# A change to a kernel

A Trainium2 kernel in raw Bass. Each change is traced through the code before it is run; then its result is given, and at the end why.

## The inputs

From the reference program:

~~~python
kernel_name = 'mk_audio_tower_d1_tok_audfeat2048_r4_64c16b'
~~~

The reference program's inputs, by name, type and shape:

~~~text
x: float32 [64, 96, 512]
L0_attn_Wq: float32 [2048, 512]
L0_attn_Wk: float32 [512, 512]
L0_attn_Wv: float32 [512, 512]
L0_attn_Wo: float32 [512, 2048]
L0_attn_qn_w: float32 [128]
L0_attn_kn_w: float32 [128]
L0_ffn_w1: float32 [1408, 512]
L0_ffn_w2: float32 [1408, 512]
L0_ffn_w3: float32 [512, 1408]
~~~

## The kernel

This version passes the check below. Parts that the changes do not touch are left out, as marked.

~~~python
import numpy as np
import concourse.bass as bass
from concourse import mybir
from contextlib import ExitStack
FP32 = mybir.dt.float32
F32R = mybir.dt.float32r
F16 = mybir.dt.float16
I32 = mybir.dt.int32
ALU = mybir.AluOpType
ACT = mybir.ActivationFunctionType
AX = mybir.AxisListType
MAX_OP = bass.bass_isa.ReduceOp.max
ADD_OP = bass.bass_isa.ReduceOp.add
B, CH, T = 64, 32, 512
P = 128
# ... lines 16 to 18 left out
STEPS = GB * NT
DMA = 16
START = 1
TOK_SCALE = float(np.float32(1.0 / np.sqrt(np.sqrt(32.0)))) ** 2
D = 512
KD = D // P
HEADS, KV, HD = 16, 4, 128
FF = 1408
# ... lines 27 to 30 left out
A_CHUNK, F_CHUNK = 1024, FF
# ... lines 32 to 36 left out
WO_LATE = range(14, 20)
TERNARY_LATE = (10, 11)
class Weights:
    def __init__(self, sb, sem):
        self.attn = sb("attn_slots", [P, (A_CHUNKS + 1) * A_CHUNK])
        self.ffn = sb("ffn_w", [P, FFN_W], F16)
        self.raw_ffn = sb("raw_ffn", [P, F_CHUNK])
        self.ident = sb("ident", [P, P])
        self.scale = sb("w_scale", [P, 4])
# ... lines 46 to 48 left out
        self.halves = self.attn[:, :].bitcast(F16)
        self.chain, self.thr_set = sem("w_chain"), sem("w_thr_set")
        self.a_hi, self.a_scaled, self.a_lo = sem("w_a_hi"), sem("w_a_scaled"), sem("w_a_lo")
# ... lines 52 to 54 left out
    def part_of(self, c):
        return [lo <= c * A_CHUNK < hi for lo, hi in ATTN_PARTS].index(True)
    def ffn_raw(self, c):
        return self.other_raw.get(c, self.raw_ffn[:, :])
    def ffn_raw_in(self, c):
        if c in IN_SPLIT:
            return self.f_in[1], DMA * (IN_SPLIT.index(c) + 1)
        if c in IN_OTHER:
            return self.f_in[2], DMA * (IN_OTHER.index(c) + 1)
# ... lines 64 to 77 stand in the diff
        dve.wait_ge(*self.ffn_raw_in(c))
        dve.wait_ge(self.thr_set, 2 if c < 2 * KD else 4)
        nc.vector.tensor_scalar(self.ternary(c), self.ffn_raw(c), self.nthr[:, c // KD:c // KD + 1], None, ALU.is_lt
                                ).then_inc(self.f_below, 1)
    def above(self, nc, dve, c):
        dve.wait_ge(self.f_below, c + 1)
        nc.vector.scalar_tensor_tensor(self.ternary(c), self.ffn_raw(c), self.thr[:, c // KD:c // KD + 1],
                                       self.ternary(c), ALU.is_gt, ALU.subtract).then_inc(self.f_done, 1)
    def raw(self, c):
        return self.attn[:, (c + 1) * A_CHUNK:(c + 2) * A_CHUNK]
    def half(self, at, n, low):
        c, off = divmod(at, A_CHUNK)
        start = (2 * c + low) * A_CHUNK + off
        return self.halves[:, start:start + n]
    def hi(self, at, n):
        return self.half(at, n, 0)
    def lo(self, at, n):
        return self.half(at, n, 1)
    def ternary(self, c):
        return self.ffn[:, c * F_CHUNK:(c + 1) * F_CHUNK]
# ... lines 98 to 121 left out
NB, NV, NE, NS, NO = 3, 2, 3 * GB, 3, 2
class TokenTiles:
    def __init__(self, sb):
# ... lines 125 to 129 left out
        VT = {0: sb("v_t0", [P, NT, P])}
        for of in ("q", "k"):
# ... lines 132 to 147 left out
def token_attention(nc, block, sem, tiles, W, rows1, qk_raw, vt, h1, tables_in, norm_in, mask_in, ident_in, w_attn,
                    w_ffn):
    with ExitStack() as ctx:
# ... lines 151 to 159 left out
        S = [pb(f"score_rows{n}") for n in range(NS)]
        ST = [pb(f"score_cols{n}") for n in range(3)]
        OUT = [pb(f"tok_out{n}") for n in range(NO)]
# ... lines 163 to 208 left out
        def _(sp):
# ... lines 210 to 215 left out
            def stack(g):
# ... lines 217 to 220 left out
                high, low = split_high(g).bitcast(FP32), split_low(g).bitcast(FP32)
                sp.dma_start(QP[p][0:3 * CH:3, :, :].bitcast(FP32), high[:, 0, :]).then_inc(done, DMA)
                sp.dma_start(KP[p][0:3 * CH:3, :, :].bitcast(FP32), high[:, 1, :]).then_inc(done, DMA)
                sp.dma_start(QP[p][1:3 * CH:3, :, :].bitcast(FP32), high[:, 0, :]).then_inc(done, DMA)
                sp.dma_start(KP[p][2:3 * CH:3, :, :].bitcast(FP32), high[:, 1, :]).then_inc(done, DMA)
                sp.wait_ge(lo_done, g + 1)
                sp.dma_start(QP[p][2:3 * CH:3, :, :].bitcast(FP32), low[:, 0, :]).then_inc(done, DMA)
                sp.dma_start(KP[p][1:3 * CH:3, :, :].bitcast(FP32), low[:, 1, :]).then_inc(done, DMA)
# ... lines 229 to 240 left out
            def load_attn(c):
                if c >= NA:
                    sp.wait_ge(a_stat, c - NA + 1)
                sp.dma_start(W.raw(c), w_attn[:, c * A_CHUNK:(c + 1) * A_CHUNK]).then_inc(a_in[c % NA], DMA)
# ... lines 245 to 258 left out
            def store_h(g):
                sp.wait_ge(h_done, g + 1)
                sp.dma_start(h1[g * P:(g + 1) * P, :], out[:, :]).then_inc(h_out, DMA)
# ... lines 262 to 304 left out
        def _(pool):
# ... lines 306 to 309 left out
            def sum_pair(g, b):
# ... lines 311 to 313 left out
                first = (STEPS * g + b) % NE
                second = (STEPS * g + GB + b) % NE
                nc.gpsimd.tensor_tensor(SUM[:, b, :], E[:, first, :], E[:, second, :], ALU.add).then_inc(summed, 1)
            def sum_third(g, b):
# ... lines 318 to 320 left out
                nc.gpsimd.tensor_tensor(SUM[:, b, :], SUM[:, b, :], E[:, third, :], ALU.add).then_inc(summed, 1)
            for g in range(3):
                lower(g)
            for g in range(NG):
                for c in A_CONVERTED[g][:1]:
                    W.attn_low(nc, pool, c)
                for b in range(GB):
                    sum_pair(g, b)
                if g == NG - 1:
                    rows1.low(nc, pool, 0)
# ... lines 331 to 333 left out
                for c in A_CONVERTED[g][1:2]:
                    W.attn_low(nc, pool, c)
                if g + 3 < NG:
                    lower(g + 3)
                for c in A_CONVERTED[g][2:]:
                    W.attn_low(nc, pool, c)
# ... lines 340 to 347 stand in the diff
                act.wait_ge(qk_in[g % 2], DMA * (g // 2 + 1))
                if g == 2:
                    act.wait_ge(stacked[0], copies(0))
                elif g > 2:
                    act.wait_ge(stacked[(g - 1) % 2], copies(g - 1))
                nc.scalar.copy(split_high(g), split_raw(g)).then_inc(hi_done, 1)
            def exps(g, u):
# ... lines 355 to 367 left out
                nc.scalar.activation(E[:, n % NE, :], ST[n % 3][:, :], ACT.Exp, scale=TOK_SCALE).then_inc(exp_done, 1)
            def bound_attn(c):
                act.wait_ge(a_in[c % NA], DMA * (c // NA + 1))
                nc.scalar.activation(W.attn[:, 0:A_CHUNK], W.raw(c), ACT.Abs, accum_out=bound[:, c:c + 1]
# ... lines 372 to 380 left out
            for g in range(NG):
                for u in range(2, STEPS + 2):
# ... lines 383 to 388 left out
                    for at, chunks, what in ((A_MEASURE_AT, A_MEASURED[g], bound_attn),
                                             (F_MEASURE_AT, F_MEASURED[g], sum_ffn),
                                             (CONVERT_AT, A_CONVERTED[g], lambda c: W.attn_high(nc, act, c))):
                        now = sorted(at[:len(chunks)])
                        if u in now:
# ... lines 394 to 401 stand in the diff
                n = ring["row", g, k]
                dve.wait_ge(s_full, n + 1)
                nc.vector.reduce_max(row_max[:, g % 2, k:k + 1], S[n % NS][:, :], AX.X).then_inc(s_free, 1)
            def take_transposed(g):
# ... lines 406 to 411 left out
                nc.vector.scalar_tensor_tensor(max_lo[:, :], S[n % NS][0:STEPS, 0:P], -1.0, max_hi[:, :].bitcast(FP32),
                                               ALU.mult, ALU.subtract).then_inc(s_free, 1)
# ... lines 414 to 435 left out
            def threshold(lo, hi):
                nc.vector.tensor_scalar(thr[:, lo:hi], gamma[:, lo:hi], 0.5 / (FF * D), 0.5 * GAMMA_EPS,
                                        ALU.mult, ALU.add).then_inc(thr_set, 1)
                nc.vector.tensor_scalar(nthr[:, lo:hi], gamma[:, lo:hi], -0.5 / (FF * D), -0.5 * GAMMA_EPS,
                                        ALU.mult, ALU.add).then_inc(thr_set, 1)
            def take_folded():
# ... lines 442 to 444 left out
                nc.vector.tensor_reduce(gamma[:, 0:2], S[n % NS][:, P:P + 2 * KD].rearrange("p (m k) -> p m k", k=KD),
                                        AX.X, ALU.add).then_inc(s_free, 1)
# ... lines 447 to 451 left out
            def scales():
# ... lines 453 to 461 left out
                nc.vector.tensor_scalar(W.scale[:, :], tmp[:, :], 2.0 ** 10, None, ALU.mult).then_inc(chain, 2)
            def take_last_sum():
                n = ring["last_sum", 0]
                dve.wait_ge(s_full, n + 1)
                nc.vector.tensor_reduce(gamma[:, 2:3], S[n % NS][:, 0:KD], AX.X, ALU.add).then_inc(s_free, 1)
                dve.wait_ge(s_free, n + 1)
                threshold(2, 3)
            def unscales():
                dve.wait_ge(chain, SCALED)
                nc.vector.tensor_tensor(tmp[:, :], W.scale[:, :], W.scale[:, :], ALU.mult).then_inc(chain, 1)
# ... lines 472 to 530 left out
        def _(pe):
# ... lines 532 to 555 left out
            def weigh(g, i):
# ... lines 557 to 561 left out
                for b in range(GB):
                    last = nc.tensor.matmul(OUT[g % NO][b * CH:(b + 1) * CH, :], VT[g % NV][:, i, b * CH:(b + 1) * CH],
                                            E[:, (STEPS * g + GB * i + b) % NE, :], start=(i == 0), stop=(i == NT - 1))
                last.then_inc(out_done, 1)
            def total(g):
# ... lines 567 to 571 left out
                for i in range(DEPTH[g] + 1, NT):
                    for b in range(GB):
                        last = nc.tensor.matmul(bank[b * CH:(b + 1) * CH, :], ones[:, 0:CH],
                                                E[:, (STEPS * g + GB * i + b) % NE, :], start=False, stop=(i == NT - 1))
                last.then_inc(s_full, 1)
# ... lines 577 to 627 left out
TOK = 64 * 32
NTT = TOK // P
SEQ = 32
BT = P // SEQ
# ... lines 632 to 639 left out
        self.mask = sb("mask", [P, SEQ])
        self.minus_half = sb("minus_half", [P, HEADS])
        self.h_ln, self.h_res, self.xn = sb("h_ln", [P, D]), sb("h_res", [P, D]), sb("xn", [P, D])
# ... lines 643 to 652 left out
        self.rope = sb("roped", [P, 1 + KV, D])
        self.rope_hr = sb("roped_hi_rows", [P, 1 + KV, D], F16)
        self.rope_lr = sb("roped_lo_rows", [P, 1 + KV, D], F16)
        late = sb("x2n_tanh_hidden", [P, 3 * D])
        self.late_raw = late[:, 0:F_CHUNK]
        self.x2n, self.th, self.hid = (late[:, n * D:(n + 1) * D] for n in range(3))
        self.kh, self.kl = (sb(name, [P, KV, P], F16) for name in ("k_hi", "k_lo"))
        self.qh, self.ql = (sb(name, [P, KV, G, P], F16) for name in ("q_hi", "q_lo"))
        self.v = sb("v", [P, KV * HD])
        self.sm, self.sd, self.pr = (sb(name, [P, HEADS, SEQ]) for name in ("scores", "scores_less_max", "probs"))
        self.mx, self.den, self.rden = (sb(name, [P, HEADS]) for name in ("row_maxima", "row_sums", "row_sums_inv"))
        self.pT = sb("probs_t", [P, KV, G * SEQ])
        self.ch, self.cl = sb("ctx_hi", [P, HEADS, P], F16), sb("ctx_lo", [P, HEADS, P], F16)
        self.h2 = sb("h2", [P, D])
        self.x2hr, self.x2lr = sb("x2_hi_rows", [P, D], F16), sb("x2_lo_rows", [P, D], F16)
        self.x2h, self.x2l = sb("x2_hi", [P, KD, P], F16), sb("x2_lo", [P, KD, P], F16)
        self.hh, self.hl = sb("hidden_hi", [P, KF, P], F16), sb("hidden_lo", [P, KF, P], F16)
        self.o_tile = sb("out_tile", [P, D])
class Rows:
    def __init__(self, tiles, sem):
        self.tiles = tiles
        self.h_ln, self.xn = tiles.h_ln, tiles.xn
# ... lines 675 to 682 left out
    def load(self, sp, n, rows):
        if not isinstance(n, int) or n > 0:
            sp.wait_ge(self.done[0], n)
        sp.dma_start(self.h_ln[:, :], rows).then_inc(self.ln_in, DMA)
    def load_constants(self, sp, tables_in, norm_in, mask_in):
        sp.dma_start(self.tiles.tables[:, :, :], tables_in).then_inc(self.const_in, DMA)
        sp.dma_start(self.tiles.norm_w[:, :, :], norm_in).then_inc(self.const_in, DMA)
        sp.dma_start(self.tiles.mask[:, :], mask_in).then_inc(self.const_in, DMA)
# ... lines 691 to 697 left out
    def scale_tables(self, nc, dve):
# ... lines 699 to 708 left out
        nc.vector.tensor_scalar(peak[:, :], peak[:, :], 1.0, 1e-30, ALU.add, ALU.max).then_inc(self.gain_set, 1)
        nc.vector.tensor_scalar(trough[:, :], trough[:, :], -1.0, -1.0, ALU.mult, ALU.add).then_inc(self.gain_set, 1)
# ... lines 711 to 726 left out
    def stats_of(self, nc, dve, n, m, src):
        stats, mv, var = self.tiles.stats, self.tiles.mv, self.tiles.var
        if m == 0:
            dve.wait_ge(self.ln_in, DMA * (n + 1))
        nc.vector.bn_stats(stats[:, m, :], src[:, :]).then_inc(self.own[m], 1)
        dve.wait_ge(self.own[m], 3 * n + 1)
        dve.sem_inc(self.own[m], 1)
        nc.vector.bn_aggr(mv[:, m, :], stats[:, m, :]).then_inc(self.own[m], 1)
        dve.wait_ge(self.own[m], 3 * n + 3)
        nc.vector.tensor_scalar(var[:, m, :], mv[:, m, 1:2], LN_EPS, X_SCALE ** -2, ALU.add, ALU.mult
                                ).then_inc(self.var_done[m], 1)
    def inv_std(self, nc, pool, n, m):
        pool.wait_ge(self.var_done[m], n + 1)
        nc.gpsimd.tensor_tensor(self.tiles.rstd[:, m, :], self.tiles.var[:, m, :], self.tiles.minus_half[:, 0:1], ALU.pow
                                ).then_inc(self.rstd_done[m], 1)
    def apply(self, nc, dve, n, m, src, dst):
        dve.wait_ge(self.rstd_done[m], n + 1)
        nc.vector.tensor_scalar(dst[:, :], src[:, :], self.tiles.mv[:, m, 0:1], self.tiles.rstd[:, m, :],
                                ALU.subtract, ALU.mult).then_inc(self.done[m], 1)
    def high(self, nc, act, n):
        act.wait_ge(self.done[0], n + 1)
        nc.scalar.copy(self.tiles.xhr[:, :], self.xn[:, :]).then_inc(self.x_hi, 1)
    def low(self, nc, pool, n):
        pool.wait_ge(self.x_hi, n + 1)
        nc.gpsimd.tensor_tensor(self.tiles.xlr[:, :], self.xn[:, :], self.tiles.xhr[:, :], ALU.subtract
                                ).then_inc(self.x_lo, 1)
def blocks(nc, block, sem, tiles, W, rows1, banks_read, h1, out):
    with ExitStack() as ctx:
# ... lines 755 to 762 left out
        tables, mask, minus_half = tiles.tables, tiles.mask, tiles.minus_half
        h_ln, h_res, xn, xh, xl = tiles.h_ln, tiles.h_res, tiles.xn, tiles.xh, tiles.xl
        ss, ms, rr, sq, ra, rb, rope = tiles.ss, tiles.ms, tiles.rr, tiles.sq, tiles.ra, tiles.rb, tiles.rope
        rope_hr, rope_lr, kh, kl, qh, ql = tiles.rope_hr, tiles.rope_lr, tiles.kh, tiles.kl, tiles.qh, tiles.ql
        v, sm, sd, pr = tiles.v, tiles.sm, tiles.sd, tiles.pr
        mx, den, rden, pT, ch, cl, h2 = tiles.mx, tiles.den, tiles.rden, tiles.pT, tiles.ch, tiles.cl, tiles.h2
        x2n, x2hr, x2lr, x2h, x2l = tiles.x2n, tiles.x2hr, tiles.x2lr, tiles.x2h, tiles.x2l
        th, hid, hh, hl, o_tile = tiles.th, tiles.hid, tiles.hh, tiles.hl, tiles.o_tile
        ident = W.ident
        out_done, res_in, ln1, ln2 = sem("b_out_done"), rows1.res_in, rows1.done[0], rows1.done[1]
# ... lines 773 to 777 left out
        r_hi, r_lo, k_turned, q_turned = sem("b_r_hi"), sem("b_r_lo"), sem("b_k_turned"), sem("b_q_turned")
        rms_q = sem("b_rms_q")
        scored, masked, sub, exped, probs = (sem("b_scored"), sem("b_masked"), sem("b_sub"), sem("b_exped"),
                                             sem("b_probs"))
        soft = sem("b_soft")
        taken, pt_out, pv, c_hi, c_lo = sem("b_taken"), sem("b_pt_out"), sem("b_pv"), sem("b_c_hi"), sem("b_c_lo")
        o_sum, h2_done = sem("b_o_sum"), sem("b_h2_done")
        x2_turned, x2_hi, x2_lo = sem("b_x2_turned"), sem("b_x2_hi"), sem("b_x2_lo")
# ... lines 786 to 788 left out
        NPROJ = 2 + KV
        FG = [range(0, 4), range(4, 8), range(8, KF)]
        NF = len(FG)
        V_CHUNKS = O_AT // A_CHUNK
        FIRST_BANK = (PROJ[0], FB[2], FB[3], PROJ[0], PROJ[1], TR[1])
        BANK = (PROJ[0], TR[1], FB[2], FB[3], PROJ[0], PROJ[1])
        DOWN_FIRST = FG[2][0]
        def bank_of(n, c):
# ... lines 797 to 804 stand in the diff
            return ap.unsqueeze(at).to_broadcast(shape)
        def context(tile, b):
            return tile[:, :, b * SEQ:(b + 1) * SEQ]
        def weighed(b):
            return FB[b][:, :].rearrange("p (u t) -> p u t", t=SEQ)
        @block.sync
        def _(sp):
            def turn_high(n, c):
                sp.wait_ge(r_hi, 5 * n + c + 1)
                if c == 0:
                    sp.wait_ge(scored, n)
                    sp.dma_start(kh[:, :, :], rope_hr[:, c, :], transpose=True).then_inc(k_turned, DMA)
                else:
                    sp.wait_ge(scored, n)
                    sp.dma_start(qh[:, c - 1, :, :], rope_hr[:, c, :], transpose=True).then_inc(q_turned, DMA)
            def turn_low(n, c):
                sp.wait_ge(r_lo, 5 * n + c + 1)
                if c == 0:
                    sp.dma_start(kl[:, :, :], rope_lr[:, c, :], transpose=True).then_inc(k_turned, DMA)
                else:
                    sp.dma_start(ql[:, c - 1, :, :], rope_lr[:, c, :], transpose=True).then_inc(q_turned, DMA)
            def turn_x2_high(n):
                sp.wait_ge(x2_hi, n + 1)
                sp.dma_start(x2h[:, :, :], x2hr[:, :], transpose=True).then_inc(x2_turned, DMA)
            def turn_x2_low(n):
                sp.wait_ge(x2_lo, n + 1)
# ... lines 831 to 838 stand in the diff
                if ffn:
                    turn_x2_high(n - 1)
# ... lines 841 to 865 stand in the diff
        @block.gpsimd
        def _(pool):
            def rope_sum(n, c):
                pool.wait_ge(roped_b, 5 * n + c + 1)
                nc.gpsimd.tensor_tensor(rope[:, c, :], ra[c % 2][:, :], rb[c % 2][:, :], ALU.add).then_inc(added, 1)
            def scale_k(n):
                pool.wait_ge(mean_sq, 3 * n + 1)
                nc.gpsimd.tensor_tensor(rr[:, 0:G], ms[:, 0:G], minus_half[:, 0:G], ALU.pow).then_inc(rms, 1)
                pool.wait_ge(added, 5 * n + 1)
                pool.wait_ge(rms, n + 1)
                view = rope[:, 0, :].rearrange("p (h d) -> p h d", d=HD)
                nc.gpsimd.tensor_tensor(view, view, bcast(rr[:, 0:G], [P, G, HD], 2), ALU.mult).then_inc(k_ready, 1)
            def rope_low(n, c):
                pool.wait_ge(r_hi, 5 * n + c + 1)
                nc.gpsimd.tensor_tensor(rope_lr[:, c, :], rope[:, c, :], rope_hr[:, c, :], ALU.subtract
                                        ).then_inc(r_lo, 1)
            def inv_rms_q(n, first_c, end_c):
                pool.wait_ge(mean_sq, 3 * n + (2 if first_c == 1 else 3))
# ... lines 884 to 922 stand in the diff
        def _(act):
            def square(n, c):
                act.wait_ge(proj, NPROJ * n + c + 1)
                if not (isinstance(n, int) and 5 * n + c < 2):
                    act.wait_ge(ssum, 5 * n + c - 1)
                nc.scalar.activation(sq[c % 2][:, :], bank_of(n, c), ACT.Square).then_inc(squared, 1)
            def tanh(n, f):
                w = len(FG[f]) * P
                act.wait_ge(f1, 2 * NF * n + 2 * f + 1)
                act.wait_ge(gated, NF * n + f + START)
                nc.scalar.activation(th[:, 0:w], FB[2 * (f % 2)][:, 0:w], ACT.Tanh, scale=0.5 / X_SCALE
                                     ).then_inc(tanhed, 1)
            def hidden_hi(n, f):
                tiles = FG[f]
                act.wait_ge(gated, NF * n + f + 1 + START)
                nc.scalar.mul(hh[:, tiles[0]:tiles[-1] + 1, :].rearrange("p k t -> p (k t)"),
                              hid[:, 0:len(tiles) * P], 2.0 ** -6).then_inc(hid_hi, 1)
            def rope_high(n, c):
                if c == 0:
                    act.wait_ge(k_ready, n + 1)
                else:
                    act.wait_ge(added, 5 * n + c + 1)
                nc.scalar.copy(rope_hr[:, c, :], rope[:, c, :]).then_inc(r_hi, 1)
# ... lines 946 to 1009 stand in the diff
                w = 2 if c == 0 else 0
                y = bank_of(n, c).rearrange("p (h d) -> p h d", d=HD)
                a = ra[c % 2][:, :].rearrange("p (h d) -> p h d", d=HD)
                b = rb[c % 2][:, :].rearrange("p (h d) -> p h d", d=HD)
                half = HD // 2
                nc.vector.tensor_tensor(a, y, bcast(tables[:, w, :], [P, G, HD], 1), ALU.mult).then_inc(roped_a, 1)
                nc.vector.tensor_tensor(b[:, :, 0:half], y[:, :, half:HD],
                                        bcast(tables[:, w + 1, 0:half], [P, G, half], 1), ALU.mult
                                        ).then_inc(roped_a, 1)
# ... lines 1019 to 1024 stand in the diff
                    dve.wait_ge(ssum, 5 * n + 1)
                    nc.vector.scalar_tensor_tensor(ms[:, 0:G], ss[:, 0:G], 1.0 / HD, bcast(W.eps_k[:, 0], [P, G], 1),
                                                   ALU.mult, ALU.add).then_inc(mean_sq, 1)
                if c == 1:
# ... lines 1029 to 1034 stand in the diff
                nc.vector.scalar_tensor_tensor(ms[:, of], ss[:, of], W.eps_q[:, :],
                                               bcast(tiles.q_gain[:, 0], [P, G * (end_c - first_c)], 1), ALU.add, ALU.mult
                                               ).then_inc(mean_sq, 1)
            def gate(n, f):
                w = len(FG[f]) * P
                dve.wait_ge(tanhed, NF * n + f + 1)
                dve.wait_ge(f1, 2 * NF * n + 2 * f + 2)
                nc.vector.scalar_tensor_tensor(hid[:, 0:w], th[:, 0:w], 1.0, FB[2 * (f % 2) + 1][:, 0:w],
                                               ALU.add, ALU.mult).then_inc(gated, 1)
            def hidden_lo(n, f):
                tiles = FG[f]
                dve.wait_ge(hid_hi, NF * n + f + 1)
                nc.vector.scalar_tensor_tensor(
                    hl[:, tiles[0]:tiles[-1] + 1, :].rearrange("p k t -> p (k t)"), hid[:, 0:len(tiles) * P], 2.0 ** -6,
                    hh[:, tiles[0]:tiles[-1] + 1, :].rearrange("p k t -> p (k t)"), ALU.mult, ALU.subtract
                ).then_inc(hid_lo, 1)
                dve.wait_ge(hid_lo, NF * n + f + 1)
            def context_lo(n, b):
                dve.wait_ge(c_hi, BT * n + b + 1)
# ... lines 1054 to 1085 stand in the diff
                    ins.then_inc(soft, 1)
                    dve.wait_ge(soft, 6 * n + step[0])
                if attn:
# ... lines 1089 to 1100 stand in the diff
                if ffn:
                    gate(n - 1, 2)
                if attn:
                    dve.wait_ge(exped, n + 1)
                    link(nc.vector.tensor_reduce(den[:, :], pr[:, :, :], AX.X, ALU.add))
                    link(nc.vector.reciprocal(rden[:, :], den[:, :]))
                    link(nc.vector.tensor_tensor(pr[:, :, :], pr[:, :, :], bcast(rden[:, :], [P, HEADS, SEQ], 2),
                                                 ALU.mult))
                    nc.vector.transpose(pT[:, :, :].rearrange("p h q -> p (h q)"),
# ... lines 1110 to 1130 stand in the diff
                    dve.wait_ge(res_in, DMA * (n + 1))
                    nc.vector.scalar_tensor_tensor(h2[:, :], PROJ[1][:, :], W.o_unscale[:, :], h_res[:, :], ALU.mult,
                                                   ALU.add).then_inc(h2_done, 1)
                    dve.wait_ge(h2_done, n + 1)
                    rows1.stats_of(nc, dve, n, 1, h2)
            over_tiles(dve, body)
        @block.tensor
        def _(pe):
# ... lines 1139 to 1144 left out
            def project(n, c):
                first = isinstance(n, int) and n == 0
                if c == 0:
                    pe.wait_ge(x_turned, 2 * DMA * (n + 1))
                if first and c == 0:
                    pe.wait_ge(W.a_lo, V_CHUNKS)
                if first and c == 3:
# ... lines 1152 to 1155 left out
                if not first:
# ... lines 1157 to 1161 left out
                    if c in (2, 3):
                        pe.wait_ge(c_lo, BT * n)
# ... lines 1164 to 1174 left out
            def gate_products(n, f, m):
                if f == 0 and m == 0:
                    pe.wait_ge(x2_turned, 2 * DMA * (n + 1))
                    pe.wait_ge(c_hi, KV * (n + 1))
                    pe.wait_ge(c_lo, KV * (n + 1))
# ... lines 1180 to 1192 left out
            def scores(n):
# ... lines 1194 to 1197 left out
                pe.wait_ge(k_turned, 2 * DMA * (n + 1))
                pe.wait_ge(q_turned, 2 * KV * DMA * (n + 1))
# ... lines 1200 to 1206 left out
                ins.then_inc(scored, 1)
# ... lines 1208 to 1221 left out
            def weigh_values(n, ffn):
# ... lines 1223 to 1231 left out
                ins.then_inc(pv, 1)
            def output_products(n):
                first = isinstance(n, int) and n == 0
# ... lines 1235 to 1238 left out
                pe.wait_ge(c_hi, BT * (n + 1))
                for k in range(HEADS):
                    at = O_AT + k * D
                    if first:
                        pe.wait_ge(W.a_lo, at // A_CHUNK + 1)
                    nc.tensor.matmul(PROJ[1][:, :], ch[:, k, :], W.hi(at, D), start=(k == 0), stop=False)
                    nc.tensor.matmul(PROJ[1][:, :], ch[:, k, :], W.lo(at, D), start=False, stop=False)
                pe.wait_ge(c_lo, BT * (n + 1))
                for k in range(HEADS):
                    at = O_AT + k * D
                    ins = nc.tensor.matmul(PROJ[1][:, :], cl[:, k, :], W.hi(at, D), start=False, stop=(k == HEADS - 1))
                ins.then_inc(o_sum, 1)
            project(0, 0)
            project(0, 1)
            def body(n, attn, ffn):
                last = isinstance(n, int) and n + 1 >= NTT
                if attn:
                    for c in range(2, NPROJ):
                        project(n, c)
                if ffn:
                    for f in (0, 1):
                        for m in range(2):
                            gate_products(n - 1, f, m)
                if attn:
                    scores(n)
                if ffn:
                    for m in range(2):
                        gate_products(n - 1, 2, m)
                if attn and not last:
# ... lines 1268 to 1279 stand in the diff
                    pe.wait_ge(W.f_done, F_CHUNKS)
            over_tiles(pe, body)
def program(nc, qk, vt, w_attn, w_ffn, tables, norm_w, mask, ident, out):
    h1 = nc.dram_tensor("h1_rows", (TOK, D), FP32, kind="Internal").ap()
    with ExitStack() as ctx:
# ... lines 1285 to 1288 left out
        W = Weights(sb_in(ctx), sem)
# ... lines 1290 to 1292 left out
        W.other_raw = {c: tokens.qk[:, :, :].rearrange("p s t -> p (s t)")[:, 0:F_CHUNK] for c in IN_SPLIT}
        W.other_raw[IN_OTHER[0]] = W.ffn[:, :].bitcast(FP32)[:, 5 * F_CHUNK:6 * F_CHUNK]
        W.other_raw[IN_OTHER[1]] = rest.late_raw
        rows1 = Rows(rest, sem)
        block = ctx.enter_context(nc.Block())
        banks_read = token_attention(nc, block, sem, tokens, W, rows1, qk, vt, h1, tables, norm_w, mask, ident, w_attn,
                                     w_ffn)
        blocks(nc, block, sem, rest, W, rows1, banks_read, h1, out)
_OUTS = [((B, CH, T), "float32")]
def _constants():
# ... lines 1303 to 1309 left out
    mask = np.where(np.arange(SEQ)[None, :] <= t, 0.0, -1e30).astype(np.float32)
    return rotary.astype(np.float32), mask, np.eye(P, dtype=np.float32)
def _tiled(w):
    return w.reshape(-1, P, w.shape[1]).transpose(1, 0, 2).reshape(P, -1)
def kernel(**inputs):
# ... lines 1315 to 1317 left out
    rotary, mask, ident = _constants()
# ... lines 1319 to 1340 left out
~~~

## The check

Each version is built for the chip and then run in the instruction-level simulator with its race detector on. The run must end, and the outputs must be finite and agree with the reference within bounds. A version can fail by a data race, a semaphore race, a deadlock, NaN or inf, wrong values, a read of memory that it has not written, or a refusal by the build. The simulator fills memory that was never written with NaN and refuses most reads of bytes that still belong to an earlier tile.

## Change 1, to the kernel above

~~~diff
--- before.py
+++ after.py
@@ -64,14 +64,14 @@
         return self.f_in[0], DMA * (IN_RAW.index(c) + 1)
     def attn_high(self, nc, act, c):
         act.wait_ge(self.chain, SCALED)
+        scale = self.scale[:, self.part_of(c):self.part_of(c) + 1]
+        nc.scalar.activation(self.raw(c), self.raw(c), ACT.Copy, scale=scale).then_inc(self.a_scaled, 1)
+        act.wait_ge(self.a_scaled, c + 1)
         if c > 0:
             act.wait_ge(self.a_lo, c)
-        scale = self.scale[:, self.part_of(c):self.part_of(c) + 1]
-        nc.scalar.activation(self.hi(c * A_CHUNK, A_CHUNK), self.raw(c), ACT.Copy, scale=scale).then_inc(self.a_hi, 1)
-        nc.scalar.activation(self.raw(c), self.raw(c), ACT.Copy, scale=scale).then_inc(self.a_scaled, 1)
+        nc.scalar.copy(self.hi(c * A_CHUNK, A_CHUNK), self.raw(c)).then_inc(self.a_hi, 1)
     def attn_low(self, nc, pool, c):
         pool.wait_ge(self.a_hi, c + 1)
-        pool.wait_ge(self.a_scaled, c + 1)
         nc.gpsimd.tensor_tensor(self.lo(c * A_CHUNK, A_CHUNK), self.raw(c), self.hi(c * A_CHUNK, A_CHUNK), ALU.subtract
                                 ).then_inc(self.a_lo, 1)
     def below(self, nc, dve, c):
@@ -340,8 +340,7 @@
                 if g == NG - 2:
                     pool.wait_ge(rows1.const_set, 1)
                     rows1.inv_std(nc, pool, 0, 0)
-            for c in WO_LATE[:2]:
-                W.attn_low(nc, pool, c)
+            W.attn_low(nc, pool, WO_LATE[0])
         @block.scalar
         def _(act):
             def raise_(g):
@@ -394,8 +393,7 @@
                             what(chunks[now.index(u)])
                     if (g, u) == (NG - 1, 5):
                         rows1.high(nc, act, 0)
-            for c in WO_LATE[:2]:
-                W.attn_high(nc, act, c)
+            W.attn_high(nc, act, WO_LATE[0])
         @block.vector
         def _(dve):
             def maximum(g, k):
@@ -797,8 +795,9 @@
             return (FIRST_BANK if isinstance(n, int) and n == 0 else BANK)[c][:, :]
         def over_tiles(eng, body):
             body(0, True, False)
-            with eng.Fori(1, NTT - 1) as n:
+            with eng.Fori(1, NTT - 2) as n:
                 body(n, True, True)
+            body(NTT - 2, True, True)
             body(NTT - 1, True, True)
             body(NTT, False, True)
         def bcast(ap, shape, at):
@@ -831,8 +830,7 @@
                 sp.dma_start(x2l[:, :, :], x2lr[:, :], transpose=True).then_inc(x2_turned, DMA)
             def body(n, attn, ffn):
                 more = attn and not (isinstance(n, int) and n + 1 >= NTT)
-                if more:
-                    rows1.load(sp, n + 1, h1[(n + 1) * P:(n + 2) * P, :])
+                two_more = more and not (isinstance(n, int) and n + 2 >= NTT)
                 if attn:
                     sp.wait_ge(h2_done, n)
                     sp.dma_start(h_res[:, :], h1[bass.ds(n * P, P), :]).then_inc(res_in, DMA)
@@ -841,25 +839,29 @@
                     turn_x2_low(n - 1)
                 if attn:
                     turn_high(n, 2)
+                    if not ffn:
+                        turn_low(n, 1)
+                    turn_high(n, 3)
                     turn_low(n, 2)
-                    turn_high(n, 3)
                     turn_high(n, 4)
                     turn_low(n, 3)
                     turn_low(n, 4)
                 if more:
                     rows1.turn(sp, n + 1)
+                if two_more:
+                    rows1.load(sp, n + 2, h1[(n + 2) * P:(n + 3) * P, :])
                 if ffn:
                     sp.wait_ge(o_out, n + START)
                     sp.dma_start(out[bass.ds((n - 1) * P, P), :], o_tile[:, :]).then_inc(out_done, DMA)
                 if more:
                     turn_high(n + 1, 0)
+                    turn_high(n + 1, 1)
                     turn_low(n + 1, 0)
-                    turn_high(n + 1, 1)
                     turn_low(n + 1, 1)
+            rows1.load(sp, 1, h1[P:2 * P, :])
             turn_high(0, 0)
+            turn_high(0, 1)
             turn_low(0, 0)
-            turn_high(0, 1)
-            turn_low(0, 1)
             for n in range(NTT + 1):
                 body(n, n < NTT, n > 0)
             sp.wait_ge(out_done, DMA * NTT + START)
@@ -884,39 +886,57 @@
                 of = slice(G * first_c, G * end_c)
                 nc.gpsimd.tensor_tensor(rr[:, of], ms[:, of], minus_half[:, 0:G * (end_c - first_c)], ALU.pow
                                         ).then_inc(rms_q, 1)
-            def next_k_q1(n):
-                rope_sum(n, 0)
-                scale_k(n)
-                rope_sum(n, 1)
-                rope_low(n, 0)
-                rope_low(n, 1)
-                inv_rms_q(n, 1, 2)
-            next_k_q1(0)
+            def first_tile():
+                rope_sum(0, 0)
+                scale_k(0)
+                rope_sum(0, 1)
+                rope_sum(0, 2)
+                rope_low(0, 0)
+                rope_sum(0, 3)
+                rope_low(0, 1)
+                rows1.inv_std(nc, pool, 1, 0)
+                rope_sum(0, 4)
+                rows1.low(nc, pool, 1)
+                inv_rms_q(0, 1, 2)
+                inv_rms_q(0, 2, 1 + KV)
+                for c in WO_LATE[1:4]:
+                    W.attn_low(nc, pool, c)
+                rope_sum(1, 0)
+                scale_k(1)
+                W.attn_low(nc, pool, WO_LATE[4])
+                rope_sum(1, 1)
+                W.attn_low(nc, pool, WO_LATE[5])
+                rope_low(1, 0)
+                rope_low(1, 1)
+                inv_rms_q(1, 1, 2)
+                rows1.inv_std(nc, pool, 2, 0)
+                rows1.inv_std(nc, pool, 0, 1)
             def body(n, attn, ffn):
-                last = isinstance(n, int) and n + 1 >= NTT
-                first = isinstance(n, int) and n == 0
+                more = attn and not (isinstance(n, int) and n + 1 >= NTT)
+                two_more = more and not (isinstance(n, int) and n + 2 >= NTT)
                 if not attn:
                     return
-                if not first and not last:
-                    rows1.inv_std(nc, pool, n + 1, 0)
+                if not ffn:
+                    first_tile()
+                    return
                 rope_sum(n, 2)
+                rope_sum(n, 3)
                 rope_low(n, 2)
-                rope_sum(n, 3)
                 rope_sum(n, 4)
                 rope_low(n, 3)
                 rope_low(n, 4)
-                if first:
-                    rows1.inv_std(nc, pool, n + 1, 0)
-                if not last:
+                if more:
                     rows1.low(nc, pool, n + 1)
                 inv_rms_q(n, 2, 1 + KV)
-                if first:
-                    for c in WO_LATE[2:5]:
-                        W.attn_low(nc, pool, c)
-                if not last:
-                    next_k_q1(n + 1)
-                if first:
-                    W.attn_low(nc, pool, WO_LATE[5])
+                if more:
+                    rope_sum(n + 1, 0)
+                    scale_k(n + 1)
+                    rope_sum(n + 1, 1)
+                    rope_low(n + 1, 0)
+                    rope_low(n + 1, 1)
+                    inv_rms_q(n + 1, 1, 2)
+                if two_more:
+                    rows1.inv_std(nc, pool, n + 2, 0)
                 rows1.inv_std(nc, pool, n, 1)
             over_tiles(pool, body)
         @block.scalar
@@ -946,64 +966,78 @@
             def copy_v(n):
                 act.wait_ge(proj, NPROJ * (n + 1))
                 nc.scalar.mul(v[:, :], bank_of(n, NPROJ - 1), V_SHIFT).then_inc(v_out, 1)
-            square(0, 0)
-            square(0, 1)
-            rope_high(0, 0)
-            rope_high(0, 1)
+            def next_k_q1(n):
+                square(n, 1)
+                rope_high(n, 0)
+                rope_high(n, 1)
+            def contexts(n):
+                act.wait_ge(pv, n + 1)
+                for b in range(BT):
+                    nc.scalar.copy(context(ch, b), weighed(b)).then_inc(c_hi, 1)
+            def exponentials(n):
+                act.wait_ge(sub, n + 1)
+                nc.scalar.activation(pr[:, :, :], sd[:, :, :], ACT.Exp).then_inc(exped, 1)
+            def first_tile():
+                for c in range(3):
+                    square(0, c)
+                rope_high(0, 0)
+                rope_high(0, 1)
+                square(0, 3)
+                rope_high(0, 2)
+                square(0, 4)
+                rope_high(0, 3)
+                copy_v(0)
+                rope_high(0, 4)
+                rows1.high(nc, act, 1)
+                W.attn_high(nc, act, WO_LATE[1])
+                W.attn_high(nc, act, WO_LATE[2])
+                exponentials(0)
+                W.attn_high(nc, act, WO_LATE[3])
+                square(1, 0)
+                square(1, 1)
+                contexts(0)
+                W.attn_high(nc, act, WO_LATE[4])
+                rope_high(1, 0)
+                W.attn_high(nc, act, WO_LATE[5])
+                rope_high(1, 1)
             def body(n, attn, ffn):
                 last = isinstance(n, int) and n + 1 >= NTT
-                first = isinstance(n, int) and n == 0
+                if not ffn:
+                    first_tile()
+                    return
                 if attn:
                     square(n, 2)
-                if ffn:
-                    act.wait_ge(ln2, n)
-                    nc.scalar.copy(x2hr[:, :], x2n[:, :]).then_inc(x2_hi, 1)
+                act.wait_ge(ln2, n)
+                nc.scalar.copy(x2hr[:, :], x2n[:, :]).then_inc(x2_hi, 1)
                 if attn:
                     square(n, 3)
+                    rope_high(n, 2)
                     square(n, 4)
-                    rope_high(n, 2)
+                    rope_high(n, 3)
                     copy_v(n)
-                    rope_high(n, 3)
-                if ffn:
-                    tanh(n - 1, 0)
-                if attn:
                     rope_high(n, 4)
+                tanh(n - 1, 0)
                 if attn and not last:
                     rows1.high(nc, act, n + 1)
-                if first:
-                    W.attn_high(nc, act, WO_LATE[2])
-                if ffn:
-                    hidden_hi(n - 1, 0)
-                    tanh(n - 1, 1)
-                    hidden_hi(n - 1, 1)
-                    tanh(n - 1, 2)
-                if first:
-                    W.attn_high(nc, act, WO_LATE[3])
-                if attn:
-                    act.wait_ge(sub, n + 1)
-                    nc.scalar.activation(pr[:, :, :], sd[:, :, :], ACT.Exp).then_inc(exped, 1)
-                if ffn:
-                    hidden_hi(n - 1, 2)
-                if first:
-                    W.attn_high(nc, act, WO_LATE[4])
-                if attn and not last:
-                    square(n + 1, 0)
-                if attn:
-                    act.wait_ge(pv, n + 1)
-                    for b in range(BT):
-                        nc.scalar.copy(context(ch, b), weighed(b)).then_inc(c_hi, 1)
-                if first:
-                    W.attn_high(nc, act, WO_LATE[5])
-                if attn and not last:
-                    square(n + 1, 1)
-                    rope_high(n + 1, 0)
-                    rope_high(n + 1, 1)
+                hidden_hi(n - 1, 0)
+                tanh(n - 1, 1)
+                hidden_hi(n - 1, 1)
+                tanh(n - 1, 2)
+                if attn:
+                    exponentials(n)
+                hidden_hi(n - 1, 2)
+                if attn:
+                    if not last:
+                        square(n + 1, 0)
+                    contexts(n)
+                    if not last:
+                        next_k_q1(n + 1)
             over_tiles(act, body)
         @block.vector
         def _(dve):
             for start in (o_out, gated, out_done):
                 dve.sem_inc(start, START)
-            def rotate(n, c):
+            def rope_parts(n, c):
                 dve.wait_ge(squared, 5 * n + c + 1)
                 if not (isinstance(n, int) and 5 * n + c < 2):
                     dve.wait_ge(added, 5 * n + c - 1)
@@ -1019,6 +1053,7 @@
                 nc.vector.tensor_tensor(b[:, :, half:HD], y[:, :, 0:half],
                                         bcast(tables[:, w + 1, half:HD], [P, G, half], 1), ALU.mult
                                         ).then_inc(roped_b, 1)
+            def square_sums(n, c):
                 nc.vector.tensor_reduce(ss[:, G * c:G * c + G], sq[c % 2][:, :].rearrange("p (h d) -> p h d", d=HD),
                                         AX.X, ALU.add).then_inc(ssum, 1)
                 if c == 0:
@@ -1029,6 +1064,9 @@
                     mean_square_q(n, 1, 2)
                 if c == KV:
                     mean_square_q(n, 2, 1 + KV)
+            def rope_low(n, c):
+                dve.wait_ge(r_hi, 5 * n + c + 1)
+                nc.vector.tensor_tensor(rope_lr[:, c, :], rope[:, c, :], rope_hr[:, c, :], ALU.subtract).then_inc(r_lo, 1)
             def mean_square_q(n, first_c, end_c):
                 dve.wait_ge(ssum, 5 * n + end_c)
                 of = slice(G * first_c, G * end_c)
@@ -1054,32 +1092,48 @@
                 nc.vector.tensor_tensor(context(cl, b), weighed(b), context(ch, b), ALU.subtract).then_inc(c_lo, 1)
             dve.wait_ge(W.chain, SCALED + 5)
             dve.wait_ge(rows1.const_set, 5)
-            rotate(0, 0)
-            rotate(0, 1)
+            rope_parts(0, 0)
+            square_sums(0, 0)
+            rope_parts(0, 1)
+            square_sums(0, 1)
+            def first_rows():
+                rope_parts(0, 2)
+                square_sums(0, 2)
+                rows1.stats_of(nc, dve, 1, 0, h_ln)
+                rope_parts(0, 3)
+                square_sums(0, 3)
+                rope_parts(0, 4)
+                square_sums(0, 4)
+                rows1.apply(nc, dve, 1, 0, h_ln, xn)
+                dve.wait_ge(r_lo, 2)
+                for c in range(2, KV + 1):
+                    rope_low(0, c)
+                W.below(nc, dve, TERNARY_LATE[0])
+                W.above(nc, dve, TERNARY_LATE[0])
+            def rows_and_gates(n, attn):
+                rows1.apply(nc, dve, n - 1, 1, h2, x2n)
+                if attn:
+                    rope_parts(n, 2)
+                dve.wait_ge(x2_hi, n)
+                nc.vector.tensor_tensor(x2lr[:, :], x2n[:, :], x2hr[:, :], ALU.subtract).then_inc(x2_lo, 1)
+                if attn:
+                    rope_parts(n, 3)
+                    square_sums(n, 2)
+                    if not (isinstance(n, int) and n + 1 >= NTT):
+                        rows1.apply(nc, dve, n + 1, 0, h_ln, xn)
+                    rope_parts(n, 4)
+                    square_sums(n, 3)
+                    square_sums(n, 4)
+                gate(n - 1, 0)
+                hidden_lo(n - 1, 0)
+                gate(n - 1, 1)
             def body(n, attn, ffn):
-                last = isinstance(n, int) and n + 1 >= NTT
-                first = isinstance(n, int) and n == 0
-                if attn and not first and not last:
-                    rows1.stats_of(nc, dve, n + 1, 0, h_ln)
+                more = attn and not (isinstance(n, int) and n + 1 >= NTT)
+                two_more = more and not (isinstance(n, int) and n + 2 >= NTT)
                 if ffn:
-                    rows1.apply(nc, dve, n - 1, 1, h2, x2n)
-                    dve.wait_ge(x2_hi, n)
-                    nc.vector.tensor_tensor(x2lr[:, :], x2n[:, :], x2hr[:, :], ALU.subtract).then_inc(x2_lo, 1)
-                if attn:
-                    for c in range(2, KV + 1):
-                        rotate(n, c)
-                if first:
-                    rows1.stats_of(nc, dve, n + 1, 0, h_ln)
-                    W.below(nc, dve, TERNARY_LATE[0])
-                    W.above(nc, dve, TERNARY_LATE[0])
-                if attn and not last:
-                    rows1.apply(nc, dve, n + 1, 0, h_ln, xn)
-                if ffn:
-                    gate(n - 1, 0)
-                    hidden_lo(n - 1, 0)
-                    gate(n - 1, 1)
-                if first:
-                    W.below(nc, dve, TERNARY_LATE[1])
+                    rows_and_gates(n, attn)
+                else:
+                    first_rows()
                 step = [0]
                 def link(ins):
                     step[0] += 1
@@ -1089,12 +1143,12 @@
                     dve.wait_ge(scored, n + 1)
                     nc.vector.transpose(sm[:, :, :].rearrange("p u k -> p (u k)"), SCORES[:, :]).then_inc(taken, 1)
                     dve.wait_ge(taken, n + 1)
+                    link(nc.vector.tensor_tensor(sm[:, :, :], sm[:, :, :], bcast(mask[:, :], [P, HEADS, SEQ], 1), ALU.add))
+                if ffn:
+                    hidden_lo(n - 1, 1)
+                if attn:
                     dve.wait_ge(rms_q, 2 * (n + 1))
                     link(nc.vector.tensor_tensor(sm[:, :, :], sm[:, :, :], bcast(rr[:, G:], [P, HEADS, SEQ], 2), ALU.mult))
-                if ffn:
-                    hidden_lo(n - 1, 1)
-                if attn:
-                    link(nc.vector.tensor_tensor(sm[:, :, :], sm[:, :, :], bcast(mask[:, :], [P, HEADS, SEQ], 1), ALU.add))
                     link(nc.vector.tensor_reduce(mx[:, :], sm[:, :, :], AX.X, ALU.max))
                     nc.vector.tensor_tensor(sd[:, :, :], sm[:, :, :], bcast(mx[:, :], [P, HEADS, SEQ], 2),
                                             ALU.subtract).then_inc(sub, 1)
@@ -1110,21 +1164,29 @@
                                         pr[:, :, :].rearrange("p u k -> p (u k)")).then_inc(pt_out, 1)
                 if ffn:
                     hidden_lo(n - 1, 2)
-                if first:
-                    W.above(nc, dve, TERNARY_LATE[1])
-                if attn:
-                    if not last:
-                        rotate(n + 1, 0)
+                if more:
+                    rope_parts(n + 1, 0)
+                    square_sums(n + 1, 0)
+                if more and not ffn:
+                    rope_parts(n + 1, 1)
+                    square_sums(n + 1, 1)
+                if attn:
                     for b in range(BT):
                         context_lo(n, b)
+                if not ffn:
+                    W.below(nc, dve, TERNARY_LATE[1])
+                    W.above(nc, dve, TERNARY_LATE[1])
                 if ffn:
                     dve.wait_ge(w3, n)
                     dve.wait_ge(out_done, DMA * (n - 1) + START)
                     nc.vector.scalar_tensor_tensor(o_tile[:, :], DOWN[:, :], 2.0 ** -6, h2[:, :], ALU.mult, ALU.add
                                                    ).then_inc(o_out, 1)
-                if attn:
-                    if not last:
-                        rotate(n + 1, 1)
+                if more and ffn:
+                    rope_parts(n + 1, 1)
+                    square_sums(n + 1, 1)
+                if two_more:
+                    rows1.stats_of(nc, dve, n + 2, 0, h_ln)
+                if attn:
                     dve.wait_ge(o_sum, n + 1)
                     if ffn:
                         dve.wait_ge(o_out, n + START)
@@ -1268,12 +1330,14 @@
                     project(n + 1, 0)
                 if ffn:
                     down_products(n - 1, range(DOWN_FIRST))
+                if attn and not ffn:
+                    project(n + 1, 1)
                 if attn:
                     weigh_values(n, ffn)
                 if ffn:
                     down_products(n - 1, range(DOWN_FIRST, KF))
                 if attn:
-                    if not last:
+                    if ffn and not last:
                         project(n + 1, 1)
                     output_products(n)
                 if isinstance(n, int) and n == 0:
~~~

### Trace

1. Hunks in order.
- `attn_high`/`attn_low`: raw(c) is scaled in place first, then copied to hi(c); the pool wait on a_scaled goes.
- Both token sections: only `WO_LATE[0]` (chunk 14) is converted there.
- `over_tiles`: Fori(1, 14), then int bodies 14, 15, 16.
- SP: h_ln is loaded two tiles ahead; turn_high/turn_low are reordered.
- Pool: `first_tile`, reordered sums, inv_std(n+2, 0) at the body's end.
- ACT: `first_tile` and a new order.
- DVE: `rotate` is split into rope_parts and square_sums; DVE does rope_low(0, 2..4) on r_lo; the mask add precedes the rr multiply; TERNARY_LATE and stats_of move.
- PE: project(1, 1) comes before weigh_values(0).

2. attn_high. raw(c) is fp32 slot c+1; hi(c) and lo(c) are the halves of slot c, which is raw(c-1). Does the early scaling hit bytes the pool still reads? Pool attn_low(c-1) reads slot c; the scaling touches only slot c+1. The write to slot c follows `act.wait_ge(self.a_lo, c)`. The read of scaled raw follows `act.wait_ge(self.a_scaled, c + 1)`, so a_hi ≥ c+1 also covers the scaling, and dropping the pool wait loses nothing. hi is the same rounding of the scaled fp32. Closed.

3. First tile, start. PE projects 0 and 1. ACT square(0,0), (0,1), then square(0,2) with ssum ≥ 1. DVE rope_parts(0,0), sums, rope_parts(0,1), sums, rope_parts(0,2) with squared ≥ 3 and added ≥ 1. Pool rope_sum 0, scale_k, sums 1 and 2, then rope_low(0,0) with r_hi ≥ 1; ACT gives it after k_ready. ACT square(0,3) needs ssum ≥ 2. DVE stats_of(1,0) needs ln_in ≥ 32, from SP load(1), which waits only for done[0] ≥ 1. rope_parts(0,3) gives roped_b 4; pool rope_sum(0,3), rope_low(0,1), inv_std(1,0). ACT rope_high(0,2) needs added ≥ 3; square(0,4) needs ssum ≥ 3; rope_parts(0,4) needs added ≥ 3. No cycle.

4. Could load(1) read h1 before its store landed? The moved load no longer follows turn_high(0,0). The waits around h_out are left out, but the single `out` buffer must be reused for later groups, and store_h(g) waits for h_done; whether the reuse waits on h_out is in the left-out lines. The old position added only an r_hi wait, which names no store. Nothing printed shows a fault.

5. r_lo now has two incrementing engines. Can wait values 3 to 5 be met by the wrong one? Pool gives 1 and 2; DVE starts after `dve.wait_ge(r_lo, 2)` and gives 3, 4, 5. The next pool increment is rope_low(1,0), behind r_hi ≥ 6. ACT's rope_high(1,0) is behind contexts(0), which waits pv ≥ 1; pv follows scores(0), which waits q_turned ≥ 128, and SP issues turn_low(0,4) only after r_lo ≥ 5. The sixth increment is strictly later. Closed. rope[:, 2..4] is overwritten by pool rope_sum(1, c) only after roped_b from DVE instructions behind those reads.

6. Late chunks. Pool: attn_low 15, 16, 17, rope_sum(1,0), scale_k(1), attn_low 18, rope_sum(1,1), attn_low 19, rope_low(1,0). ACT: high 15, 16, exponentials(0), high 17, square(1,0), square(1,1), contexts(0), high 18, rope_high(1,0), high 19, rope_high(1,1). High 17 needs a_lo ≥ 17, done. exponentials(0) needs sub, hence rms_q ≥ 2; both inv_rms_q precede attn_low 15. rope_sum(1,0) needs roped_b 6: DVE reaches it after pT, with squared 6. High 19 needs a_lo ≥ 19, from pool low 18 after scale_k(1), whose mean_sq ≥ 4 comes from square_sums(1,0). square(1,1) needs proj ≥ 8: PE issues project(1,1) before weigh_values(0). DVE waits squared 7 before context_lo; ACT supplies it before contexts. No cycle.

7. project(1,1) writes TR[1], where project(0,5) left v. Has copy_v(0) read it? Formerly weigh_values stood between. Lines 1157-1161 are left out, but scores(0) waits q_turned ≥ 128, which needs rope_high(0,4), now issued after copy_v(0) on ACT. The Trainium skill's PSUM page calls ScalarE's queue strict FIFO, and project(1,0) also waits on x_turned ≥ 64, which needs rows1.high(1), later still. The read is ordered ahead. project(1,0) in PROJ[0] follows square(0,3) and rope_parts(0,3) through the same chain.

8. Steady tile n=5. DVE: apply(4,1), rope_parts(5,2), x2lr, rope_parts(5,3), square_sums(5,2), apply(6,0), rope_parts(5,4). ACT: square(5,2), x2hr, square(5,3), rope_high(5,2), square(5,4). square(5,4) waits ssum ≥ 28, the (5,2) sum, issued once squared ≥ 29 from square(5,3). rope_parts(5,4) needs squared 30 and added ≥ 28 from rope_sum(5,2). sq[0] is reused only after its sum. apply(6,0) needs rstd_done ≥ 7, from pool in body 4. Pool rows1.low(6) needs ACT high(6), after tanh(4,0), whose f1 needs only x2 turns and PE. Closed.

9. h_ln prefetch. load(n+2) waits done[0] ≥ n+2, given by apply(n+1,0), the last reader. stats_of(n+2,0) waits ln_in ≥ 16(n+3). It rewrites var and mv after apply(n+1,0), which had waited for inv_std(n+1,0). The own counts stay 3n+1, 3n+3 in order. For n=14 two_more is false on SP, pool and DVE alike; in the loop n+2 ≤ 15. SP issues load(n+2) before its o_out wait, so DVE's stats cannot wait on it in a cycle.

10. SP order. turn_low has no scored wait, but turn_high(n+1, 0) and (n+1, 1) wait scored ≥ n+1 just before on the same queue. k_turned and q_turned waits take full totals, and the next tile's DMAs start after scored, so no early fill. All transposes remain on SP.

11. Mask first: (s + mask)·rr. Masked entries become -1e30·rr; rr is a positive inverse root of a mean square with eps, so the product stays huge, negative and finite for ordinary data; exp gives 0. Entries with mask 0 are unchanged. The links are mask, multiply, max, sum, reciprocal, multiply: still six, matching 6n. rr[:, G:] is rewritten, first by inv_rms_q(n+1,1,2), only after mean_sq 3(n+1)+2, later on DVE than the read.

12. TERNARY_LATE keeps order 10 then 11; above waits f_below ≥ c+1; late_raw is reused by x2n only in body 1, behind on DVE, and by tanh behind PE's `W.f_done, F_CHUNKS`. DVE reaches it before its o_sum wait. The final body, n=16, skips every attn part. DVE's rope_low is SBUF to SBUF, fp16 out, legal.

13. No fault found. The riskiest access is project(1,1) into TR[1]; copy_v(0)'s read there is closed by `pe.wait_ge(q_turned, 2 * KV * DMA * (n + 1))` with copy_v(0) ahead of rope_high(0,4). The left-out bank waits in project and the h_out wait keep some doubt. The forecast is a pass.

Verdict before the run: it passes the check (chance of passing: 80 in 100).

### Result

The version passed the check. It also gave the right result on a Trainium2 chip.

## Why change 1 passed

A near version failed with a data race:

~~~text
RaceCondition: Serialization hazard (transpose DMA then transpose DMA): the earlier instruction completes at semaphore $179 >= 16 and engine SP has only waited for $179 >= 0 when the current instruction issues; two descriptor streams (different issuing engines or SWDGE queues) may have crossbar transposes in flight at the same time. On trn2 both complete with status ok while whole source rows can land in the wrong columns of both destinations. Make that engine wait for the value the earlier instruction completes at, its full completion count: a smaller count, or waiting only until the earlier instruction has issued, is not enough.
Earlier instruction:
[cut]
~~~

From that version to this one (the hunks that bear on the fault; 13 others are left out):

~~~diff
--- before.py
+++ after.py
@@ -838,13 +838,17 @@
                     turn_x2_high(n - 1)
                     turn_x2_low(n - 1)
-                if attn and not first:
+                if attn:
                     turn_high(n, 2)
+                    if not ffn:
+                        turn_low(n, 1)
                     turn_high(n, 3)
-                if attn:
                     turn_low(n, 2)
+                    turn_high(n, 4)
                     turn_low(n, 3)
                     turn_low(n, 4)
                 if more:
                     rows1.turn(sp, n + 1)
+                if two_more:
+                    rows1.load(sp, n + 2, h1[(n + 2) * P:(n + 3) * P, :])
                 if ffn:
                     sp.wait_ge(o_out, n + START)
@@ -852,10 +856,11 @@
                 if more:
                     turn_high(n + 1, 0)
+                    turn_high(n + 1, 1)
                     turn_low(n + 1, 0)
-                    turn_high(n + 1, 1)
                     turn_low(n + 1, 1)
             rows1.load(sp, 1, h1[P:2 * P, :])
+            turn_high(0, 0)
+            turn_high(0, 1)
             turn_low(0, 0)
-            turn_low(0, 1)
             for n in range(NTT + 1):
                 body(n, n < NTT, n > 0)
@@ -957,11 +964,4 @@
                     act.wait_ge(added, 5 * n + c + 1)
                 nc.scalar.copy(rope_hr[:, c, :], rope[:, c, :]).then_inc(r_hi, 1)
-            def turn_high(n, c, waited=False):
-                if not waited:
-                    act.wait_ge(r_hi, 5 * n + c + 1)
-                if c == 0:
-                    act.dma_start(kh[:, :, :], rope_hr[:, c, :], transpose=True).then_inc(k_turned, DMA)
-                else:
-                    act.dma_start(qh[:, c - 1, :, :], rope_hr[:, c, :], transpose=True).then_inc(q_turned, DMA)
             def copy_v(n):
                 act.wait_ge(proj, NPROJ * (n + 1))
@@ -982,17 +982,12 @@
                     square(0, c)
                 rope_high(0, 0)
-                turn_high(0, 0)
+                rope_high(0, 1)
                 square(0, 3)
-                rope_high(0, 1)
-                turn_high(0, 1)
                 rope_high(0, 2)
                 square(0, 4)
-                turn_high(0, 2)
                 rope_high(0, 3)
                 copy_v(0)
-                turn_high(0, 3)
                 rope_high(0, 4)
                 rows1.high(nc, act, 1)
-                turn_high(0, 4)
                 W.attn_high(nc, act, WO_LATE[1])
                 W.attn_high(nc, act, WO_LATE[2])
@@ -1017,15 +1012,12 @@
                 if attn:
                     square(n, 3)
+                    rope_high(n, 2)
                     square(n, 4)
-                    rope_high(n, 2)
                     rope_high(n, 3)
                     copy_v(n)
                     rope_high(n, 4)
-                    act.wait_ge(r_hi, 5 * n + 5)
                 tanh(n - 1, 0)
-                if attn:
-                    turn_high(n, 4, waited=True)
-                    if not last:
-                        rows1.high(nc, act, n + 1)
+                if attn and not last:
+                    rows1.high(nc, act, n + 1)
                 hidden_hi(n - 1, 0)
                 tanh(n - 1, 1)
~~~

The place most easily broken is the set of tile transposes that the change reorders on SP. The passing version issues all the printed ones there. `rows1.turn(sp, n + 1)` takes the same engine, and ACT only produces their sources, as in `nc.scalar.copy(rope_hr[:, c, :], rope[:, c, :]).then_inc(r_hi, 1)`. What keeps it right is `sp.dma_start(qh[:, c - 1, :, :], rope_hr[:, c, :], transpose=True)` and its kh, kl and ql siblings: one descriptor stream.

The near version put an ACT `turn_high`, with `act.dma_start(kh[:, :, :], rope_hr[:, c, :], transpose=True)`, next to `turn_low` on SP. The only producer wait before `turn_low(0, 0)` was on `r_lo`. That proves that the Pool subtraction finished, not that ACT's transpose landed. The message says so: SP had waited only for `$179 >= 0` where 16 was needed. The pair is likely ACT's `turn_high(0, 0)` and SP's `turn_low(0, 0)`, with $179 likely `k_turned`; the message names neither. Buffers kh and kl differ, so data dependence alone asks for no wait.

The rule is in the message, and the Trainium skill's DMA page states the same: a later stream's first transpose must wait for the earlier stream's full completion count. The remaining moves rest on other waits, among them the printed ones on `a_scaled`, `a_lo`, `r_lo`, `ssum`, `q_turned` and `done[0]`.

The trace in hindsight. The forecast was right. Step 10 holds the deciding fact, "All transposes remain on SP", but states it in passing without the stream rule; step 13 ranks project(1,1) as riskiest instead.

Step 8 is false in "whose f1 needs only x2 turns and PE": `gate_products(4, 0, 0)` also has `pe.wait_ge(c_hi, KV * (n + 1))` and the same for `c_lo`, both 20. ACT and DVE reach 20 in body 4, so the ordering still closes.

Step 4 is false in "The old position added only an r_hi wait": the old load also followed `turn_low(0, 0)` and `turn_low(0, 1)`, which wait on `r_lo`. Those waits name no store either, so its conclusion stands.

Step 4 leaned on left-out waits for the h1 store. Step 7 closed copy_v(0)'s read of the bank through printed waits, and step 13 kept a doubt over the left-out bank waits in `project`. The pass settles both for the simulator; the chip run gave a right result, which proves no ordering.

To carry over. When a change reorders DMA transposes or moves them between SP and ACT, list the issuing engine of each one; if two streams appear, look for a wait on the earlier stream's full completion count, since a wait on the producer of the source data does not order them.
